# A change to a kernel

A Trainium2 kernel in Tile for eight cores. Each change is traced through the code before it is run; then its result is given, and at the end why.

## The inputs

From the reference program:

~~~python
kernel_name = 'mk_xattn_ffn_d1_seqx_r2_0ca223'
~~~

The reference program's inputs, by name, type and shape, before any split over the cores:

~~~text
x: bfloat16 [4, 1024, 1024]
ctx_1024: bfloat16 [4, 1024, 512]
L0_xattn_in_proj_w: bfloat16 [1024, 512]
L0_xattn_conv_w: bfloat16 [1024, 4]
L0_xattn_conv_b: bfloat16 [1024]
L0_xattn_x_proj_w: bfloat16 [64, 1024]
L0_xattn_dt_proj_w: bfloat16 [1024, 32]
L0_xattn_dt_proj_b: bfloat16 [1024]
L0_xattn_A_log: bfloat16 [1024, 16]
L0_xattn_D: bfloat16 [1024]
L0_ffn_W_base: bfloat16 [1024, 1024]
L0_ffn_b_base: bfloat16 [1024]
L0_ffn_W_router: bfloat16 [8, 1024]
L0_ffn_A_w: bfloat16 [8, 8, 1024]
L0_ffn_B_w: bfloat16 [8, 1024, 8]
~~~

## The kernel

This version passes the check below. Parts that the changes do not touch are left out, as marked.

~~~python
from contextlib import ExitStack
from concourse import mybir, bass
from concourse.libnrt import PhysicalAddress, get_dma_mask_from_physical, logical_to_physical_core_id
AF = mybir.ActivationFunctionType
ALU = mybir.AluOpType
ET = mybir.EngineType
bf = mybir.dt.bfloat16
f32 = mybir.dt.float32
CHUNKS = [512, 256, 256]
STARTS = [0, 512, 768]
L = 1024
P = 128
def input_shard_spec():
    b = ("core_a", "core_b")
    return {
        "x": (b, None, None),
        "ctx_1024": (b, None, None),
        "L0_xattn_in_proj_w": ("hbm", None),
        "L0_xattn_conv_w": ("hbm", None),
        "L0_xattn_conv_b": ("hbm",),
        "L0_xattn_x_proj_w": (None, "hbm"),
        "L0_xattn_dt_proj_w": ("hbm", None),
# ... lines 23 to 28 stand in the diff
        _body(ctx, tc, ins, outs)
def _body(ctx, tc, ins, outs):
    nc = tc.nc
    out = outs[0]
    x = ins["x"]
    NCH = len(CHUNKS)
    TM = max(CHUNKS)
    pid = nc.sync.partition_id()
    pid2 = nc.partition_id(engines={ET.SP, ET.Pool})
    hs = nc.sync.snap(pid % 2)
    hn = nc.sync.snap(1 - hs)
    hp_ = nc.tensor.snap(nc.tensor.partition_id() % 2)
    cst = ctx.enter_context(tc.sbuf_pool(name="cst", bufs=1))
    pa = ctx.enter_context(tc.sbuf_pool(name="pa", bufs=4))
    ph = ctx.enter_context(tc.sbuf_pool(name="ph", bufs=6))
    pc = ctx.enter_context(tc.sbuf_pool(name="pc", bufs=1))
    pw = ctx.enter_context(tc.sbuf_pool(name="pw", bufs=1))
    p2 = ctx.enter_context(tc.sbuf_pool(name="p2", bufs=2))
    psd = ctx.enter_context(tc.psum_pool(name="psd", bufs=2))
    psy = ctx.enter_context(tc.psum_pool(name="psy", bufs=2))
    psm = ctx.enter_context(tc.psum_pool(name="psm", bufs=2))
    def mm(out, lhsT, rhs, start, stop):
        nc.tensor.matmul(out, lhsT=lhsT, rhs=rhs, start=start, stop=stop, skip_group_check=True)
    wz = ph.tile([P, 512], bf, name="wz", tag="h")
    nc.vector.memset(wz[:], 0.0)
    wact = cst.tile([P, 2], f32, name="wact")
    nc.vector.memset(wact[:], 0.0)
    def pe_warm(n):
        wp = psm.tile([P, 512], f32, name="wp", tag="m")
        for _ in range(n):
            mm(wp[:], wz[:, 0:P], wz[:], True, True)
    def pe_dummy(n):
        wp = psm.tile([P, 512], f32, name="wd", tag="m")
        for _ in range(n):
            mm(wp[:, 0:256], wz[:, 0:P], wz[:, 0:256], True, True)
    def act_table(func):
        nc.scalar.activation(out=wact[:, 1:2], in_=wact[:, 0:1], func=func)
    ident = cst.tile([P, P], bf, name="ident")
    nc.gpsimd.memset(ident[:], 1.0)
    nc.gpsimd.affine_select(out=ident[:], in_=ident[:], pattern=[[1, P]], compare_op=ALU.is_equal,
                            fill=0.0, base=0, channel_multiplier=-1)
    ones = cst.tile([P, P], bf, name="ones")
    nc.vector.memset(ones[:], 1.0 / 1024.0)
    mhalf = cst.tile([P, 1], f32, name="mhalf")
    nc.vector.memset(mhalf[:], -0.5)
    al16 = cst.tile([P, 4, 16], bf, name="al16")
    nc.scalar.dma_start(out=al16[:], in_=ins["L0_xattn_A_log"][:, :].rearrange("(j p) n -> p j n", p=P))
    ipn = ph.tile([P, 4, 512], bf, name="ipn", tag="h")
    nc.sync.dma_start(out=ipn[:], in_=ins["L0_xattn_in_proj_w"][:, :].rearrange("(j p) d -> p j d", p=P))
    ctxT = pw.tile([P, 8, L], bf, name="ctxT", tag="wt")
    ctxn = [ph.tile([P, 4, 512], bf, name="ctxn0", tag="h"), ctxT[:, 4:6, :].rearrange("p a (b c) -> p (a b) c", c=512)]
    def ctx_load(g, n=1):
        nc.sync.dma_start(out=ctxn[g // 2][:, (g % 2) * 2:(g % 2) * 2 + 2 * n, :],
                          in_=ins["ctx_1024"][0, g * 256:(g + n) * 256, :].rearrange("(j p) d -> p j d", p=P))
    ctx_load(0)
# ... lines 84 to 90 stand in the diff
    cb16 = cst.tile([P, 4], bf, name="cb16")
    nc.sync.dma_start(out=cb16[:], in_=ins["L0_xattn_conv_b"][:].rearrange("(j p) -> p j", p=P))
    xpn = p2.tile([64, 512], bf, name="xpn", tag="ot")
    nc.sync.dma_start(out=xpn[:], in_=ins["L0_xattn_x_proj_w"][:, :])
    dtn = cst.tile([P, 4, 32], bf, name="dtn")
    nc.sync.dma_start(out=dtn[:], in_=ins["L0_xattn_dt_proj_w"][:, :].rearrange("(j p) r -> p j r", p=P))
    db16 = cst.tile([P, 4], bf, name="db16")
    nc.sync.dma_start(out=db16[:], in_=ins["L0_xattn_dt_proj_b"][:].rearrange("(j p) -> p j", p=P))
    D16 = cst.tile([P, 4], bf, name="D16")
    nc.sync.dma_start(out=D16[:], in_=ins["L0_xattn_D"][:].rearrange("(j p) -> p j", p=P))
    sz = cst.tile([P, 4, L], bf, name="sz")
    for j in range(4):
        nc.sync.dma_start(out=sz[:, j, :], in_=x[0, bass.ds(hs * 512 + j * P, P), :])
# ... lines 104 to 109 left out
    zreg = [nc.dram_tensor(f"zt{i}", [ZR + 2048], bf) for i in range(4)]
    zts = [zreg[k] for k in ZMAP]
    cds = nc.dram_tensor("cds", [16, L], bf)
    def zfill(i):
        nc.sync.dma_start(out=zreg[i][0:ZR].rearrange("(p f) -> p f", p=P), in_=zer)
    xnat = cst.tile([P, 4, 1024], bf, name="xnat")
    blk = 0
    blkof = {}
    for c in range(NCH):
# ... lines 119 to 122 left out
    def xnat_load(c, k):
        r0 = STARTS[c] + k * 128
        rows = bass.ds(hs * (CHUNKS[c] // 2) + r0, 128)
        b = blkof[(c, k)]
        nc.sync.dma_start(out=xnat[:, b, 0:512], in_=x[0, rows, bass.ds(hs * 512, 512)])
        nc.sync.dma_start(out=xnat[:, b, 512:1024], in_=x[0, rows, bass.ds(hn * 512, 512)])
    cbf = cst.tile([P, 4], f32, name="cbf")
    dbf = cst.tile([P, 4], f32, name="dbf")
# ... lines 131 to 133 left out
    Af = cst.tile([P, 4, 16], f32, name="Af")
    def a_prep():
        nc.scalar.activation(out=Af[:], in_=al16[:], func=AF.Exp)
        nc.vector.tensor_scalar(out=Af[:], in0=Af[:], scalar1=-1.0, scalar2=None, op0=ALU.mult)
    def evac(eng, out, in_):
        if eng == "A":
            nc.scalar.activation(out=out, in_=in_, func=AF.Copy)
        else:
            nc.vector.tensor_copy(out=out, in_=in_)
    nc.vector.tensor_scalar(out=cw16[:], in0=cw16[:], scalar1=0.5, scalar2=None, op0=ALU.mult)
    cdg = cst.tile([P, 16, P], bf, name="cdg")
    nc.gpsimd.affine_select(out=cdg[:], in_=cw16[:].rearrange("p j k -> p (j k)").unsqueeze(2).to_broadcast([P, 16, P]),
                            pattern=[[0, 16], [1, P]], compare_op=ALU.is_equal, fill=0.0, base=0, channel_multiplier=-1)
    nc.gpsimd.affine_select(out=cbd, in_=cb16[:].unsqueeze(2).to_broadcast([P, 4, P]),
                            pattern=[[0, 4], [1, P]], compare_op=ALU.is_equal, fill=0.0, base=0, channel_multiplier=-1)
    Ddg = cst.tile([P, 4, P], bf, name="Ddg")
    nc.gpsimd.affine_select(out=Ddg[:], in_=D16[:].unsqueeze(2).to_broadcast([P, 4, P]),
                            pattern=[[0, 4], [1, P]], compare_op=ALU.is_equal, fill=0.0, base=0, channel_multiplier=-1)
    ipT = cst.tile([P, 4, 512], bf, name="ipT")
    def ip_tr():
        pts = [psm.tile([P, 512], bf, name="pti", tag="m") for _ in range(2)] + [psy.tile([P, 512], bf, name="pti", tag="y") for _ in range(2)]
        for dk in range(4):
            for j in range(4):
                nc.tensor.transpose(pts[dk][:, j * P:(j + 1) * P], ipn[:, j, dk * P:(dk + 1) * P], ident[:])
            evac("A" if dk % 2 else "D", ipT[:, dk, :], pts[dk][:])
    def ctx_tr(g, e0, e1, pool=psm, tag="m"):
        for d2 in range(2):
            pt = pool.tile([P, 2, 2, P], bf, name="pt2", tag=tag)
            for d in range(2):
                dk = d2 * 2 + d
                for j in range(2):
                    nc.tensor.transpose(pt[:, d, j, :], ctxn[g // 2][:, (g % 2) * 2 + j, dk * P:(dk + 1) * P], ident[:])
            evac(e1 if d2 else e0, ctxT[:, d2 * 2:d2 * 2 + 2, g * 256:(g + 1) * 256], pt[:].rearrange("p d j t -> p d (j t)"))
    xpT = cst.tile([P, 4, 64], bf, name="xpT")
    dtT = cst.tile([32, 512], bf, name="dtT")
    def small_tr():
        pt = psd.tile([P, 4, 64], bf, name="pt3", tag="db")
        for j in range(4):
            nc.tensor.transpose(pt[:, j, :], xpn[:, j * P:(j + 1) * P], ident[0:64, 0:64])
        evac("A", xpT[:], pt[:])
        pt = psd.tile([32, 512], bf, name="pt4", tag="db")
        for j in range(4):
            nc.tensor.transpose(pt[:, j * P:(j + 1) * P], dtn[:, j, :], ident[:])
        evac("A", dtT[:], pt[:])
    zst = cst.tile([P, 4, 2, 6], f32, name="zst")
    zmv = cst.tile([P, 4, 2], f32, name="zmv")
    zrs = cst.tile([P, 4], f32, name="zrs")
    znb = cst.tile([P, 4], f32, name="znb")
    def z_stats(js):
        for j in js:
            for k in range(2):
                nc.vector.bn_stats(out=zst[:, j, k, :], in_=sz[:, j, k * 512:(k + 1) * 512])
            nc.vector.bn_aggr(out=zmv[:, j, :], in_=zst[:, j, :, :])
    def z_fin():
        nc.vector.tensor_scalar(out=zrs[:], in0=zmv[:, :, 1], scalar1=1e-5, scalar2=None, op0=ALU.add)
        nc.gpsimd.tensor_tensor(out=zrs[:], in0=zrs[:], in1=mhalf[:, 0:1].to_broadcast([P, 4]), op=ALU.pow)
    def z_fin2():
        nc.vector.scalar_tensor_tensor(out=znb[:], in0=zmv[:, :, 0], scalar=-1.0, in1=zrs[:], op0=ALU.mult, op1=ALU.mult)
    def z_silu(js):
        for j in js:
# ... lines 194 to 213 stand in the diff
        dpa = PhysicalAddress.from_phys(dphys)
        return dict(pid=dpa.pnc, routing_id=dpa.rid, dma_engine_mask=get_dma_mask_from_physical(arm.pa.phys, dphys))
    S = [dict() for _ in range(NCH)]
    u = cst.tile([P, 4, L], bf, name="u")
    xT = cst.tile([P, 8, 512], bf, name="xT")
    XI, XD, DU, DG = {}, {}, {}, {}
    def fe_alloc(g):
        XI[g] = xin = ph.tile([P, 4, 515], bf, name="xin", tag="h")
        if g == 0:
            nc.gpsimd.memset(xin[:, :, 0:3], 0.0)
        else:
            nc.gpsimd.tensor_copy(out=xin[:, :, 0:3], in_=halo[:])
    HL = cst.tile([P, 4, 16], bf, name="HL")
    HL0 = cst.tile([P, 16], bf, name="HL0")
    halo = cst.tile([P, 4, 3], bf, name="halo")
    def fe_in(g, o, N, ets, engs):
        c0 = g * 512
        for et in ets:
            pi = psm.tile([P, N], f32, name="pi", tag="m")
            for dk in range(4):
                mm(pi[:], ipT[:, dk, et * P:(et + 1) * P], ctxT[:, dk, c0 + o:c0 + o + N], dk == 0, dk == 3)
            evac(engs[et % 2], XI[g][:, et, 3 + o:3 + o + N], pi[:])
    IN = {}
    def fe_in0(hf, q, pool, tag, eng=None):
        o = hf * 256
        t = pool.tile([P, 2, 256], f32, name="pi0", tag=tag)
        for e in range(2):
            et = q * 2 + e
            for dk in range(4):
                mm(t[:, e, :], ipT[:, dk, et * P:(et + 1) * P], ctxT[:, dk, o:o + 256], dk == 0 and e == 0, False)
# ... lines 244 to 246 left out
    def fe_in0e(hf, q, eng):
        o = hf * 256
        evac(eng, XI[0][:, q * 2:q * 2 + 2, 3 + o:259 + o], IN[hf, q][:])
    TH = {}
    def fe_conv0(hf, q):
        o = hf * 256
        TH[hf, q] = t = psy.tile([P, 2, 256], f32, name="pv0", tag="y")
        for e in range(2):
            et = q * 2 + e
            mm(t[:, e, :], cbd[:, et, :], half, e == 0, False)
            for k in range(4):
                mm(t[:, e, :], cdg[:, et * 4 + k, :], XI[0][:, et, o + k:o + k + 256], False, False)
# ... lines 259 to 262 left out
    def fe_u0(hf, q):
        o = hf * 256
        nc.vector.scalar_tensor_tensor(out=u[:, q * 2:q * 2 + 2, o:o + 256], in0=TH["t"][:, hf * 2 + q, :, :], scalar=1.0,
                                       in1=TH[hf, q][:], op0=ALU.add, op1=ALU.mult)
    def fe_dt0(hf, pool, tag):
        o = hf * 256
        tiles = [pool.tile([P, 2, 256], f32, name="pd0", tag=tag) for _ in range(2)]
        for et in range(4):
            pd = tiles[et // 2][:, et % 2, :]
            mm(pd, dtT[:, et * P:(et + 1) * P], XD[0][0:32, o:o + 256], et % 2 == 0, False)
            mm(pd, dtT[:, et * P:(et + 1) * P], xdr[0:32, o:o + 256], False, False)
# ... lines 274 to 278 left out
    def fe_conv_pe(g, ets):
        for et in ets:
            PV[et] = pv = psm.tile([P, 512], f32, name="pv", tag="m")
            for k in range(4):
                mm(pv[:], cdg[:, et * 4 + k, :], XI[g][:, et, k:k + 512], k == 0, k == 3)
    def fe_conv_act(g, ets):
        c0 = g * 512
        for et in ets:
            nc.scalar.activation(out=u[:, et, c0:c0 + 512], in_=PV[et][:], func=AF.Silu, scale=2.0, bias=cbf[:, et:et + 1])
    def fe_xd(g, o, N, eng, pool=psm, tag="m"):
        c0 = g * 512 + o
        px = pool.tile([64, N], f32, name="px", tag=tag)
        for et in range(4):
            mm(px[:], xpT[:, et, :], u[:, et, c0:c0 + N], et == 0, et == 3)
        if g not in XD:
            XD[g] = p2.tile([64, 512], bf, name="xd", tag="xd", bufs=1)
        evac(eng, XD[g][:, o:o + N], px[:])
    def fe_send(g, o, N, si):
        c0 = g * 512 + o
        for arm in tc.SwitchCoreId([ET.Pool], n=256):
            me = arm.logical % 8
            cc.remote_dma(xdr[:, c0:c0 + N], XD[g][:, o:o + N], remote_sem=sem_x[si], **dest(arm, me ^ 1))
    def fe_recv(g, o, N, si):
        c0 = g * 512 + o
        cc.wait_inc(sem_x[si], 16, acquire=[xdr[:, c0:c0 + N]])
    def fe_bsum(g, o=0, N=512):
        c0 = g * 512 + o
        nc.vector.tensor_tensor(out=xdr[32:64, c0:c0 + N], in0=XD[g][32:64, o:o + N], in1=xdr[32:64, c0:c0 + N], op=ALU.add)
    def fe_cst(g, o=0, N=512):
        c0 = g * 512 + o
        nc.sync.dma_start(out=cds[:, c0:c0 + N], in_=xdr[48:64, c0:c0 + N])
    def fe_c0(hf):
        o = hf * 256
        if hf == 0:
            S[0]["Cb"] = pc.tile([P, 16, 512], bf, name="Cb", tag="Cb0")
        for n in range(0, 16, 8):
            nc.sync.dma_start(out=S[0]["Cb"][:, n:n + 8, o:o + 256], in_=cds[n:n + 8, o:o + 256].unsqueeze(0).to_broadcast([P, 8, 256]))
    def fe_c(cs):
        for c in cs:
            T, cc0 = CHUNKS[c], STARTS[c]
            S[c]["Cb"] = Cb = pc.tile([P, 16, T], bf, name="Cb", tag=["Cb0", "Cb1", "Cb0"][c])
            q = 2048 // T
            for n in range(0, 16, q):
                nc.sync.dma_start(out=Cb[:, n:n + q, :], in_=cds[n:n + q, cc0:cc0 + T].unsqueeze(0).to_broadcast([P, q, T]))
    def fe_bdma(js):
        for j in js:
            dst = zts[j][0:P * 2049].rearrange("(p f) -> p f", f=2049)[:, 0:2048].rearrange("p (n t) -> n p t", t=P)[:, :, 0]
            nc.sync.dma_start(out=dst, in_=xdr[32:48, j * P:(j + 1) * P])
    def fe_bload(js):
        for j in js:
            DG[j] = dg = pc.tile([P, 2048], bf, name="dg", tag=f"dg{j % 6}")
            nc.sync.dma_start(out=dg[:], in_=zts[j][0:ZR].rearrange("(p f) -> p f", p=P))
# ... lines 331 to 346 left out
    def fe_dt_pe(g, ets):
        c0 = g * 512
        for et in ets:
            PV[et] = pd = psm.tile([P, 512], f32, name="pd", tag="m")
            mm(pd[:], dtT[:, et * P:(et + 1) * P], XD[g][0:32, :], True, False)
            mm(pd[:], dtT[:, et * P:(et + 1) * P], xdr[0:32, c0:c0 + 512], False, True)
# ... lines 353 to 362 left out
    def fe_xT(g, j0, eng, ets=range(4)):
        n = len(ets)
        pt = psm.tile([P, 2, n * P], bf, name="ptx", tag="m")
# ... lines 366 to 369 left out
    def fe_ac(c):
        if c > 0:
            c0 = STARTS[c]
            S[c]["ac"] = ac = p2.tile([P, 4, 16], f32, name="ac", tag="ac")
            nc.vector.tensor_tensor(out=ac[:], in0=Af[:], in1=dl[:, :, c0:c0 + 1].to_broadcast([P, 4, 16]), op=ALU.mult)
            nc.scalar.activation(out=ac[:], in_=ac[:], func=AF.Exp)
    def sc_alloc(c):
        S[c]["yg"] = pw.tile([P, 2, 4, CHUNKS[c] // 2], bf, name="yg", tag=f"yg{c}")
    PIECES = []
# ... lines 379 to 384 left out
    NP = len(PIECES)
# ... lines 386 to 423 left out
    def p_late_carry():
        for et in range((HL_FROM + 3) // 4):
            n1 = min(16, (HL_FROM - et * 4) * 4)
            nc.vector.tensor_tensor(out=hp_tile(512, et)[:, 0:n1], in0=S[1]["ac"][:, et, 0:n1], in1=HL[:, et, 0:n1], op=ALU.mult)
# ... lines 428 to 431 left out
    def p_db(i, hf):
# ... lines 433 to 437 left out
        for b in range(2):
            nA = n0 + hf * hn_ + b * per
            for j in range(nb):
                mm(db[:, b * per:(b + 1) * per, j * P:(j + 1) * P], xT[:, t0 // P + j, et * P:(et + 1) * P],
                   DG[t0 // P + j][:, nA * P:(nA + per) * P], j == 0, False)
            if t0 > 0:
                mm(db[:, b * per:(b + 1) * per, 0:1], ident[:], HP[(t0, et)][:, nA:nA + per].unsqueeze(2), False, True)
    def p_ts(i, hf):
        c, et, n0, nn, t0, T = PIECES[i]
        hn_, db = nn // 2, DB[i, hf]
        nc.vector.tensor_tensor_scan(
            out=HT[i][:, hf * hn_:(hf + 1) * hn_, :].rearrange("p n t -> p (n t)"),
            data0=AT[i][:, hf * hn_:(hf + 1) * hn_, :].rearrange("p n t -> p (n t)"),
            data1=db[:].rearrange("p n t -> p (n t)"), initial=0.0, op0=ALU.mult, op1=ALU.add)
    def p_mul(i, hf=None):
# ... lines 453 to 456 left out
        eng.tensor_tensor(out=h[:, a:b, :], in0=h[:, a:b, :], in1=S[c]["Cb"][:, n0 + a:n0 + b, t0 - STARTS[c]:t0 - STARTS[c] + T], op=ALU.mult)
    def p_sum(i):
        if not 0 <= i < NP:
            return
        c, et, n0, nn, t0, T = PIECES[i]
        if n0 == 0:
            PY[(t0, et)] = py = psy.tile([P, T], f32, name="py", tag="y")
            mm(py[:], Ddg[:, et, :], u[:, et, t0:t0 + T], True, False)
        py = PY[(t0, et)]
        for n in range(nn):
            mm(py[:], ident[:], HT[i][:, n, :], False, n0 + n == 15)
    def gate_aps(i):
# ... lines 469 to 471 left out
        return (S[c]["yg"][:, a0:a1, et, :], PY[(t0, et)][:].rearrange("p (a t) -> p a t", t=h),
                sz[:, et, t0:t0 + T].rearrange("p (a t) -> p a t", t=h))
    def p_gate(i):
        if not 0 <= i < NP:
            return
        c, et, n0, nn, t0, T = PIECES[i]
        if n0 + nn < 16:
            return
        yg, py, z = gate_aps(i)
        if c == 0 and et < 3:
            evac("A", yg, py)
        else:
            nc.vector.tensor_tensor(out=yg, in0=py, in1=z, op=ALU.mult)
    def p_gate_z(i):
        yg, py, z = gate_aps(i)
        nc.gpsimd.tensor_tensor(out=yg, in0=yg, in1=z, op=ALU.mult)
    def ysl(c, i, t0, t1):
        if i < 4:
            return S[c]["yg"][:, bass.ds(hp_, 1), i, t0:t1].rearrange("p a t -> p (a t)")
        return ya[c][:, i - 4, t0:t1]
    def y_send(c):
        yg = S[c]["yg"]
# ... lines 494 to 516 stand in the diff
            nc.sync.dma_start(out=ran[8:72, q * 512:(q + 1) * 512],
                              in_=ins["L0_ffn_A_w"][:, :, bass.ds(hv * 512, 512)].rearrange("e r d -> (e r) d"))
        WS["bwn"] = bwn = stg[:, 1024:1536].rearrange("p (o e r) -> p o e r", o=8, e=8)
        for e in range(8):
            for q, hv in ((0, hs), (1, hn)):
                nc.sync.dma_start(out=bwn[:, q * 4:(q + 1) * 4, e, :],
                                  in_=ins["L0_ffn_B_w"][e, bass.ds(hv * 512, 512), :].rearrange("(j p) r -> p j r", p=P))
# ... lines 524 to 563 stand in the diff
            pp = psm.tile([P, 4, P], f32, name="pp", tag="m")
            for i in range(4):
                mm(pp[:, i, :], xnat[:, b, (g * 4 + i) * P:(g * 4 + i + 1) * P], ident[:], i == 0, False)
# ... lines 567 to 580 stand in the diff
        f = F[(c, k)]
        f["ra"] = ra = p2.tile([P, 75], f32, name="ra", tag="ra", bufs=1)
        f["nm"] = nm = ra[:, 72:73]
        f["va"] = va = p2.tile([P, 2], f32, name="va", tag="va")
        f["rs"] = va[:, 1:2]
        f["lc"] = lc = p2.tile([P, 72], f32, name="lc", tag="lc", bufs=1)
        f["m8"] = m8 = p2.tile([P, 8], f32, name="m8", tag="m8")
        f["gw"] = gw = p2.tile([P, 8], f32, name="gw", tag="gw")
        return [
            lambda: nc.vector.tensor_copy(out=ra[:], in_=f["pr"][:]),
            lambda: nc.vector.scalar_tensor_tensor(out=va[:, 0:1], in0=nm, scalar=ra[:, 73:74], in1=ra[:, 74:75], op0=ALU.mult, op1=ALU.add),
            lambda: nc.vector.scalar_tensor_tensor(out=lc[:], in0=CSb[:], scalar=nm, in1=ra[:, 0:72], op0=ALU.mult, op1=ALU.add),
# ... lines 593 to 595 left out
    def ffn_rs(c, k):
        f = F[(c, k)]
        nc.gpsimd.tensor_tensor(out=f["rs"], in0=f["va"][:, 0:1], in1=mhalf[:], op=ALU.pow)
    def ffn_exp(c, k):
        f = F[(c, k)]
        nc.scalar.activation(out=f["gw"][:], in_=f["gw"][:], func=AF.Exp, scale=f["rs"])
    def ffn_g(c, k, g):
        WT = WTH["w"]
        f = F[(c, k)]
        if g == 0:
            f["t1"] = p2.tile([P, 1024], bf, name="t1", tag="t1", bufs=1)
        po = psm.tile([P, 512], f32, name="po", tag="m")
        for i in range(8):
            mm(po[:], f["x2"][:, i, :], WT[:, i, g * 512:(g + 1) * 512], i == 0, i == 7)
        nc.scalar.activation(out=f["t1"][:, g * 512:(g + 1) * 512], in_=po[:], func=AF.Copy, scale=f["rs"])
    def ffn_b(c, k):
# ... lines 612 to 621 stand in the diff
            lambda: nc.vector.scalar_tensor_tensor(out=hg[:, 0:64].rearrange("p (e r) -> p e r", r=8), in0=lc[:, 8:72].rearrange("p (e r) -> p e r", r=8),
# ... lines 623 to 631 stand in the diff
        b = blkof[(c, k)]
        if 0 in halves:
            f["ot"] = p2.tile([P, 1024], bf, name="ot", tag="ot")
        ot = f["ot"]
        for g in halves:
            po = psm.tile([P, 512], f32, name="po2", tag="m")
            mm(po[:], ident[:], xnat[:, b, g * 512:(g + 1) * 512], True, False)
            for i in range(4):
                mm(po[:, i * P:(i + 1) * P], ysl(c, g * 4 + i, k * P, (k + 1) * P), ident[:], False, False)
            if eng == "A":
                mm(po[:], ident[:], f["t1"][:, g * 512:(g + 1) * 512], False, False)
            mm(po[:], f["aug"][:], Bw[:, g * 512:(g + 1) * 512], False, True)
            if eng == "A":
                evac("A", ot[:, g * 512:(g + 1) * 512], po[:])
# ... lines 646 to 655 stand in the diff
        pog = [psm.tile([P, 512], f32, name="pog0", tag="m"), psy.tile([P, 512], f32, name="pog1", tag="y")]
        pp = [psm.tile([P, 4, P], f32, name="pp", tag="m") for _ in range(2)]
        def pp_y(g):
            for i in range(4):
                mm(pp[g][:, i, :], ident[:], ysl(c, g * 4 + i, k * P, (k + 1) * P), False, i == 3)
        def por_y(g):
            for i in range(4):
                mm(por[g][:, i * P:(i + 1) * P], ysl(c, g * 4 + i, k * P, (k + 1) * P), ident[:], False, False)
        for g in range(2):
            for i in range(4):
                mm(pp[g][:, i, :], xnat[:, b, (g * 4 + i) * P:(g * 4 + i + 1) * P], ident[:], i == 0, False)
            if g == 0:
                pp_y(0)
        for g in range(2):
            mm(por[g][:], ident[:], xnat[:, b, g * 512:(g + 1) * 512], True, False)
        por_y(0)
        evac("A", x2[:, 0:4, :], pp[0][:])
        nc.vector.tensor_tensor(out=sq[:, 0:4, :], in0=x2[:, 0:4, :], in1=x2[:, 0:4, :], op=ALU.mult)
        for i in range(4):
            mm(pog[0][:], x2[:, i, :], WT[:, i, 0:512], i == 0, False)
        pp_y(1)
        evac("A", x2[:, 4:8, :], pp[1][:])
        nc.vector.tensor_tensor(out=sq[:, 4:8, :], in0=x2[:, 4:8, :], in1=x2[:, 4:8, :], op=ALU.mult)
        por_y(1)
        ffn_pr(c, k)
        for j, op in enumerate(ffn_a(c, k)):
            op()
            if j == 3:
                ffn_rs(c, k)
        for i in range(4, 8):
            mm(pog[0][:], x2[:, i, :], WT[:, i, 0:512], False, i == 7)
        for i in range(8):
            mm(pog[1][:], x2[:, i, :], WT[:, i, 512:1024], i == 0, i == 7)
        ffn_exp(c, k)
        for op in ffn_b(c, k):
            op()
        t1 = p2.tile([P, 1024], bf, name="t1", tag="t1", bufs=1)
        f["ot"] = ot = p2.tile([P, 1024], bf, name="ot", tag="ot")
        ffn_aug(c, k)
        for g in range(2):
            mm(por[g][:], f["aug"][:], Bw[:, g * 512:(g + 1) * 512], False, True)
        for g in range(2):
            nc.scalar.activation(out=t1[:, g * 512:(g + 1) * 512], in_=pog[g][:], func=AF.Copy, scale=f["rs"])
            nc.vector.tensor_tensor(out=ot[:, g * 512:(g + 1) * 512], in0=por[g][:], in1=t1[:, g * 512:(g + 1) * 512], op=ALU.add)
            o_send(c, k, [g], 3 + g)
    def o_send(c, k, halves=(0, 1), si=None):
        Tt = CHUNKS[c] // 2
        for arm in tc.SwitchCoreId([ET.Pool], n=256):
            me = arm.logical % 8
            bb, hh = me // 2, me % 2
            r0 = STARTS[c] + hh * Tt + k * P
            for q in halves:
                col = (q ^ hh) * 512
                cc.remote_dma(gat[bb, r0:r0 + P, col:col + 512], F[(c, k)]["ot"][:, q * 512:(q + 1) * 512],
                              remote_sem=sem_o[blkof[(c, k)] if si is None else si], **dest(arm, 0))
    def store(c, k):
        Tt, c0 = CHUNKS[c] // 2, STARTS[c]
        with tc.If(pid2 == 0):
            ge = gat[:, c0:c0 + 2 * Tt, :].rearrange("b (h t) d -> b h t d", h=2)[:, :, k * P:(k + 1) * P, :]
            oe = out[:, c0:c0 + 2 * Tt, :].rearrange("b (h t) d -> b h t d", h=2)[:, :, k * P:(k + 1) * P, :]
            cc.wait_inc(sem_o[blkof[(c, k)]], 2 * (4 * 16 + 4 * 8), acquire=[gat[:, c0 + h * Tt + k * P:c0 + h * Tt + (k + 1) * P, :] for h in range(2)])
            for h in range(2):
                nc.sync.dma_start(out=oe[:, h], in_=ge[:, h])
    def store_half(c, g, si):
        Tt, c0 = CHUNKS[c] // 2, STARTS[c]
        with tc.If(pid2 == 0):
            r = [(slice(c0 + h * Tt, c0 + (h + 1) * Tt), slice((g ^ h) * 512, (g ^ h) * 512 + 512)) for h in range(2)]
            cc.wait_inc(sem_o[si], 4 * 16 + 4 * 8, acquire=[gat[:, a, b] for a, b in r])
            for a, b in r:
                nc.sync.dma_start(out=out[:, a, b], in_=gat[:, a, b])
    LAG = 3
    hooks, mid = {}, {}
    def at(i, *fs):
# ... lines 729 to 735 stand in the diff
                if not D:
                    D["l"] = mk(c, k)
                for j in js:
                    D["l"][j]()
# ... lines 740 to 768 stand in the diff
    at(2, lambda: p_mul(1), lambda: fe_xT(0, 2, "A", [1, 2, 3]))
    at(3, lambda: ctx_tr(2, "A", "A"), lambda: ctx_tr(3, "A", "A"))
    after(3, 0, lambda: z_stats([2]))
# ... lines 772 to 807 stand in the diff
        casts()
        ctx_tr(0, "D", "A")
        ctx_tr(1, "D", "A", psy, "y")
        fe_alloc(0)
        small_tr()
        fe_in0(0, 0, psm, "m", "D")
        fe_in0(0, 1, psm, "m", "A")
        z_stats([0])
        th_alloc()
        fe_conv0(0, 0)
        fe_conv0(0, 1)
# ... lines 819 to 824 left out
        fe_xd(0, 0, 256, "D", psy, "y")
        fe_send(0, 0, 256, 0)
# ... lines 827 to 831 left out
        fe_recv(0, 0, 256, 0)
# ... lines 833 to 837 left out
        fe_bsum(0, 0, 256)
        fe_cst(0, 0, 256)
# ... lines 840 to 843 left out
        sc_alloc(0)
# ... lines 845 to 855 left out
        fe_xd(0, 256, 256, "A")
        fe_send(0, 256, 256, 1)
# ... lines 858 to 863 left out
        fe_recv(0, 256, 256, 1)
# ... lines 865 to 872 left out
        fe_bsum(0, 256, 256)
        fe_cst(0, 256, 256)
        fe_c0(1)
        p_db(1, 1)
        fe_du(0, 256, 256, [0])
        act_table(AF.Exp)
        fe_xT(0, 2, "A", [0])
        ac0 = p_late0()
        p_ts(1, 1)
        p_carry(1)
        p_late0b(ac0)
        p_exp(2)
# ... lines 885 to 891 stand in the diff
                p_scan(i, 0)
                for f in mid.get((i, 0), []):
                    f()
            if 2 < i < NP:
                p_carry(i - 1)
                p_mul(i - 1)
            if i == NP - 1:
                p_mul(i, 0)
            for k in sums(i):
                p_sum(k)
            if i < NP:
# ... lines 903 to 905 left out
            if i == NP - 1:
                p_mul(i, 1)
            for k in sums(i):
                p_gate(k)
# ... lines 910 to 915 left out
        y_send(2)
        store(1, 0)
# ... lines 918 to 920 left out
~~~

## The check

Each version is built for the chip and then run in the instruction-level simulator with its race detector on. The run must end, and the outputs must be finite and agree with the reference within bounds. A version can fail by a data race, a semaphore race, a deadlock, NaN or inf, wrong values, a read of memory that it has not written, or a refusal by the build. The simulator fills memory that was never written with NaN and refuses most reads of bytes that still belong to an earlier tile. Tile gives a tile its slot at its first write; tiles of one tag take their slots in the order in which the code first writes them, while other ready work may be reordered; a deadlock over slots is found when the kernel is built.

## Change 1, to the kernel above

~~~diff
--- before.py
+++ after.py
@@ -23,6 +23,7 @@
         "L0_xattn_dt_proj_b": ("hbm",),
         "L0_xattn_A_log": ("hbm", None),
         "L0_xattn_D": ("hbm",),
+        "L0_ffn_W_base": (None, ("core_a", "core_b", "hbm")),
     }
 def kernel(tc, ins, outs):
     with ExitStack() as ctx:
@@ -84,7 +85,8 @@
     cw16 = cst.tile([P, 4, 4], bf, name="cw16")
     nc.sync.dma_start(out=cw16[:], in_=ins["L0_xattn_conv_w"][:, :].rearrange("(j p) k -> p j k", p=P))
     ctx_load(1)
-    Bw = cst.tile([66, 1024], bf, name="Bw")
+    Bw = cst.tile([73, 1024], bf, name="Bw")
+    WR = cst.tile([P, 8, 74], bf, name="WR")
     dl = cst.tile([P, 4, L], bf, name="dl")
     cbd, half = dl[:, 2, 512:1024].rearrange("p (j e) -> p j e", e=P), dl[:, 3, 512:768]
     nc.vector.memset(half, 0.5)
@@ -194,20 +196,21 @@
             nc.scalar.activation(out=sz[:, j, :], in_=sz[:, j, :], func=AF.Silu, scale=zrs[:, j:j + 1], bias=znb[:, j:j + 1])
     xdr = cst.tile([64, L], bf, name="xdr")
     ya = [cst.tile([P, 4, CHUNKS[c] // 2], bf, name=f"ya{c}") for c in range(NCH)]
+    wd = nc.dram_tensor("wd", [P, 8, 1152], bf)
+    scr = nc.dram_tensor("scr", [NCH, 2], bf)
     gat = nc.dram_tensor("gat", [4, L, 1024], bf)
     WTH = {}
     def wt_alloc():
-        WTH["w"] = WT = pw.tile([P, 8, 1098], bf, name="WT", tag="wt")
-        nc.gpsimd.memset(WT[:, :, 1096:1097], -1.0 / 1024.0)
-        nc.gpsimd.memset(WT[:, :, 1097:1098], 1.0 / 1024.0)
+        WTH["w"] = pw.tile([P, 8, 1024], bf, name="WT", tag="wt")
     CSb = cst.tile([P, 72], f32, name="CSb")
     nsend = 2 * sum(c // 256 for c in CHUNKS)
     cc = ctx.enter_context(tc.collective(
         replica_groups=[list(range(8))],
-        shared_outs=[xdr[:], gat[:, :, :]] + [t[:] for t in ya], sems=3 + 2 * NCH + 2))
+        shared_outs=[xdr[:], gat[:, :, :], wd[:, :, :]] + [t[:] for t in ya], sems=4 + 2 * NCH + 2))
     sem_x = cc.sems[0:3]
     sem_y = cc.sems[3:3 + NCH]
-    sem_o = cc.sems[3 + NCH:]
+    sem_o = cc.sems[3 + NCH:-1]
+    sem_w = cc.sems[-1]
     def dest(arm, peer):
         me = arm.logical % 8
         dphys = logical_to_physical_core_id(arm.logical - me + peer, arm.node_id_4 & 1, trn_type="TRN2")
@@ -494,23 +497,43 @@
         for arm in tc.SwitchCoreId([ET.Pool], n=256):
             me = arm.logical % 8
             cc.remote_dma(ya[c][:], yg[:, 1 - me % 2, :, :], remote_sem=sem_y[c], **dest(arm, me ^ 1))
+    def y_recv(c):
+        cc.wait_inc(sem_y[c], 16, acquire=[ya[c][:]])
+        nc.sync.dma_start(out=scr[c:c + 1, :], in_=ya[c][0:1, 0, 0:2])
     WS = {}
-    def w_load(jp):
-        WS[jp] = wn = pw.tile([P, 2, 1024], bf, name="wn", tag="wn")
-        r = bass.ds((hs if jp < 2 else hn) * 512 + (jp % 2) * 256, 256)
-        for q, hv in ((0, hs), (1, hn)):
-            nc.sync.dma_start(out=wn[:, :, q * 512:(q + 1) * 512],
-                              in_=ins["L0_ffn_W_base"][r, bass.ds(hv * 512, 512)].rearrange("(j p) d -> p j d", p=P))
-    def w_tr(jp, k2):
+    wst = pw.tile([P, 2176], bf, name="wst", tag="wn")
+    wraw, wmine = wst[:, 0:1024].rearrange("p (o d) -> p o d", d=P), wst[:, 1024:2176]
+    colsel = cst.tile([P, 8, 8], bf, name="colsel")
+    def w_load():
+        nc.sync.dma_start(out=wraw, in_=ins["L0_ffn_W_base"][:, :].rearrange("(o p) d -> p o d", p=P))
+    def w_init():
+        nc.gpsimd.memset(wmine[:, 1024:1152], 0.0)
+        nc.gpsimd.memset(colsel[:], 0.0)
+        nc.gpsimd.memset(colsel[:].rearrange("p a b -> p (a b)")[:, ::9], 1.0)
+    def w_tr():
+        pt = psm.tile([P, 8, P], bf, name="ptw", tag="m")
+        for o in range(8):
+            nc.tensor.transpose(pt[:, o, :], wraw[:, o, :], ident[:])
+        evac("A", wmine[:, 0:1024], pt[:].rearrange("p o d -> p (o d)"))
+    def w_sum():
+        ps = psm.tile([8, P], f32, name="pcs", tag="m")
+        for o in range(8):
+            mm(ps[:], colsel[:, o, :], wmine[:, o * P:(o + 1) * P], o == 0, o == 7)
+        evac("A", wmine[0:8, 1024:1152], ps[:])
+    def w_send():
+        WS["inc"] = cc.remote_dma_broadcast_einops(wd[:, :, :], wmine, remote_sem=sem_w, repeat="R p f -> S p R f")
+    def w_recv():
         WT = WTH["w"]
-        wn = WS[jp]
-        pt = psm.tile([P, 4, 256], bf, name="ptw", tag="m")
-        for k in range(4):
-            for j in range(2):
-                nc.tensor.transpose(pt[:, k, j * P:(j + 1) * P], wn[:, j, (k2 * 4 + k) * P:(k2 * 4 + k + 1) * P], ident[:])
-        evac("A", WT[:, k2 * 4:k2 * 4 + 4, jp * 256:(jp + 1) * 256], pt[:])
+        cc.wait_inc(sem_w, WS["inc"], acquire=[wd[:, :, :]])
+        for kq, kv in ((0, hs), (1, hn)):
+            for oq, ov in ((0, hs), (1, hn)):
+                nc.sync.dma_start(out=WT[:, kq * 4:kq * 4 + 4, oq * 512:oq * 512 + 512],
+                                  in_=wd[:, bass.ds(kv * 4, 4), bass.ds(ov * 512, 512)])
+        for oq, ov in ((0, hs), (1, hn)):
+            nc.sync.dma_start(out=Bw[65:73, oq * 512:oq * 512 + 512].rearrange("r (o f) -> r o f", f=P),
+                              in_=wd[bass.ds(ov * 4, 4), :, 1024:1152].rearrange("o r f -> r o f"))
     def wr_load():
-        stg = pw.tile([P, 2048], bf, name="stg", tag="wn")
+        stg = pw.tile([P, 2176], bf, name="stg", tag="wn")
         WS["ran"] = ran = stg[0:72, 0:1024]
         for q, hv in ((0, hs), (1, hn)):
             nc.sync.dma_start(out=ran[0:8, q * 512:(q + 1) * 512], in_=ins["L0_ffn_W_router"][:, bass.ds(hv * 512, 512)])
@@ -524,40 +547,28 @@
         for q, hv in ((0, hs), (1, hn)):
             nc.sync.dma_start(out=Bw[64:65, q * 512:(q + 1) * 512], in_=ins["L0_ffn_b_base"][bass.ds(hv * 512, 512)].unsqueeze(0))
     def wr_tr():
-        WT, ran = WTH["w"], WS["ran"]
+        ran = WS["ran"]
         pt = psm.tile([P, 8, 72], bf, name="ptr", tag="m")
         for k in range(8):
             nc.tensor.transpose(pt[:, k, :], ran[:, k * P:(k + 1) * P], ident[0:72, 0:72])
-        evac("A", WT[:, :, 1024:1096], pt[:])
+        evac("A", WR[:, :, 0:72], pt[:])
+        nc.gpsimd.memset(WR[:, :, 72:73], -1.0 / 1024.0)
+        nc.gpsimd.memset(WR[:, :, 73:74], 1.0 / 1024.0)
     def wb_tr():
         bwn = WS["bwn"]
         pt = psm.tile([64, 8, P], bf, name="ptb", tag="m")
         for ob in range(8):
             nc.tensor.transpose(pt[:, ob, :], bwn[:, ob, :, :].rearrange("p e r -> p (e r)"), ident[:])
         nc.scalar.activation(out=Bw[0:64, :], in_=pt[:].rearrange("p a b -> p (a b)"), func=AF.Copy, scale=2.0)
-    def w_cs(g):
-        WT = WTH["w"]
-        if g == 2:
-            pcs = psm.tile([P, 72], f32, name="pcs2", tag="m")
-            for k in range(8):
-                mm(pcs[:], ones[:], WT[:, k, 1024:1096], k == 0, k == 7)
-            nc.scalar.activation(out=CSb[:], in_=pcs[:], func=AF.Copy, scale=1024.0)
-            return
-        if g == 0:
-            WS["cs"] = p2.tile([1, 1024], bf, name="cs", tag="ot")
-        cs = WS["cs"]
-        pcs = psm.tile([P, 512], f32, name="pcs", tag="m")
+    def wr_sum():
+        pcs = psm.tile([P, 72], f32, name="pcs2", tag="m")
         for k in range(8):
-            mm(pcs[:], ones[:], WT[:, k, g * 512:(g + 1) * 512], k == 0, k == 7)
-        nc.scalar.activation(out=cs[:, g * 512:(g + 1) * 512], in_=pcs[0:1, :], func=AF.Copy, scale=1024.0)
-        if g == 1:
-            nc.sync.dma_start(out=Bw[65:66, :], in_=cs[:])
+            mm(pcs[:], ones[:], WR[:, k, 0:72], k == 0, k == 7)
+        nc.scalar.activation(out=CSb[:], in_=pcs[:], func=AF.Copy, scale=1024.0)
     F = {}
     def ffn_x2(c, k):
         b = blkof[(c, k)]
         f = F[(c, k)] = {}
-        if k == 0:
-            cc.wait_inc(sem_y[c], 16, acquire=[ya[c][:]])
         f["x2"] = x2 = p2.tile([P, 8, P], bf, name="x2", tag="x2", bufs=1)
         f["sq"] = sq = p2.tile([P, 8, P], bf, name="sq", tag="sq", bufs=1)
         for g in range(2):
@@ -567,14 +578,13 @@
             for i in range(4):
                 mm(pp[:, i, :], ident[:], ysl(c, g * 4 + i, k * P, (k + 1) * P), False, i == 3)
             evac("A", x2[:, g * 4:(g + 1) * 4, :], pp[:])
-        nc.gpsimd.tensor_tensor(out=sq[:], in0=x2[:], in1=x2[:], op=ALU.mult)
+            nc.scalar.activation(out=sq[:, g * 4:(g + 1) * 4, :], in_=pp[:], func=AF.Square)
     def ffn_pr(c, k):
-        WT = WTH["w"]
         f = F[(c, k)]
         x2, sq = f["x2"], f["sq"]
         f["pr"] = pr = psm.tile([P, 75], f32, name="pr", tag="m")
         for i in range(8):
-            mm(pr[:, 0:74], x2[:, i, :], WT[:, i, 1024:1098], i == 0, False)
+            mm(pr[:, 0:74], x2[:, i, :], WR[:, i, :], i == 0, False)
         for i in range(8):
             mm(pr[:, 74:75], sq[:, i, :], ones[:, 0:1], False, i == 7)
     def ffn_a(c, k):
@@ -612,10 +622,10 @@
         f = F[(c, k)]
         gw, m8, lc, rs, nm = f["gw"], f["m8"], f["lc"], f["rs"], f["nm"]
         gs = p2.tile([P, 1], f32, name="gs", tag="gs")
-        f["hg"] = hg = p2.tile([P, 66], bf, name="hg", tag="hg", bufs=1)
+        f["hg"] = hg = p2.tile([P, 73], bf, name="hg", tag="hg", bufs=1)
         return [
             lambda: nc.vector.scalar_tensor_tensor(out=gw[:], in0=lc[:, 0:8], scalar=m8[:, 1:2], in1=gw[:], op0=ALU.is_ge, op1=ALU.mult, accum_out=gs[:]),
-            lambda: nc.vector.tensor_tensor(out=hg[:, 65:66], in0=nm, in1=rs, op=ALU.mult),
+            lambda: nc.vector.tensor_tensor(out=hg[:, 65:73], in0=nm.to_broadcast([P, 8]), in1=rs.to_broadcast([P, 8]), op=ALU.mult),
             lambda: nc.vector.reciprocal(out=gs[:], in_=gs[:]),
             lambda: nc.vector.memset(hg[:, 64:65], 1.0),
             lambda: nc.vector.tensor_tensor(out=gs[:], in0=gs[:], in1=rs, op=ALU.mult),
@@ -623,9 +633,9 @@
                                                    scalar=gs[:, 0:1], in1=gw[:].unsqueeze(2).to_broadcast([P, 8, 8]), op0=ALU.mult, op1=ALU.mult)]
     def ffn_aug(c, k):
         f = F[(c, k)]
-        pg = psm.tile([66, P], bf, name="pg", tag="m")
+        pg = psm.tile([73, P], bf, name="pg", tag="m")
         nc.tensor.transpose(pg[:], f["hg"][:], ident[:])
-        f["aug"] = aug = p2.tile([66, P], bf, name="aug", tag="aug")
+        f["aug"] = aug = p2.tile([73, P], bf, name="aug", tag="aug")
         evac("A", aug[:], pg[:])
     def ffn_out(c, k, eng, halves=(0, 1)):
         f = F[(c, k)]
@@ -646,10 +656,10 @@
             else:
                 nc.vector.tensor_tensor(out=ot[:, g * 512:(g + 1) * 512], in0=po[:], in1=f["t1"][:, g * 512:(g + 1) * 512], op=ALU.add)
     def ffn_tail(c, k):
+        cc.wait_inc(sem_y[c], 16, acquire=[ya[c][:]])
         WT = WTH["w"]
         b = blkof[(c, k)]
         f = F[(c, k)] = {}
-        cc.wait_inc(sem_y[c], 16, acquire=[ya[c][:]])
         f["x2"] = x2 = p2.tile([P, 8, P], bf, name="x2", tag="x2", bufs=1)
         f["sq"] = sq = p2.tile([P, 8, P], bf, name="sq", tag="sq", bufs=1)
         por = [psd.tile([P, 512], f32, name="por", tag="db") for _ in range(2)]
@@ -729,7 +739,7 @@
         hooks.setdefault(i, []).extend(fs)
     def after(i, hf, *fs):
         mid.setdefault((i, hf), []).extend(fs)
-    def ffn_steps(s0, c, k, fast=False):
+    def ffn_steps(s0, c, k):
         A, B = {}, {}
         def run(D, mk, *js):
             def go():
@@ -740,29 +750,15 @@
             return go
         at(s0, lambda: ffn_x2(c, k))
         at(s0 + 1, lambda: ffn_pr(c, k))
-        if not fast:
-            after(s0 + 2, 0, run(A, ffn_a, 0, 1, 3))
-            after(s0 + 2, 1, run(A, ffn_a, 2), lambda: ffn_rs(c, k))
-            after(s0 + 3, 0, run(A, ffn_a, 4))
-            after(s0 + 3, 1, run(A, ffn_a, 5))
-            at(s0 + 3, lambda: ffn_g(c, k, 0), lambda: ffn_exp(c, k))
-            after(s0 + 4, 0, run(B, ffn_b, 0, 1))
-            after(s0 + 4, 1, run(B, ffn_b, 2, 3))
-            at(s0 + 4, lambda: ffn_g(c, k, 1))
-            after(s0 + 5, 0, run(B, ffn_b, 4, 5))
-            at(s0 + 5, lambda: ffn_aug(c, k))
-            at(s0 + 6, lambda: ffn_out(c, k, "A"))
-            at(s0 + 7, lambda: o_send(c, k))
-        else:
-            after(s0 + 2, 0, run(A, ffn_a, 0, 1, 3))
-            after(s0 + 2, 1, run(A, ffn_a, 2, 4, 5), lambda: ffn_rs(c, k))
-            at(s0 + 2, lambda: ffn_g(c, k, 0), lambda: ffn_exp(c, k))
-            after(s0 + 3, 0, run(B, ffn_b, 0, 1, 2, 3))
-            after(s0 + 3, 1, run(B, ffn_b, 4, 5))
-            at(s0 + 3, lambda: ffn_g(c, k, 1))
-            after(s0 + 4, 0, lambda: ffn_aug(c, k))
-            at(s0 + 4, lambda: ffn_out(c, k, "A"))
-            at(s0 + 5, lambda: o_send(c, k))
+        after(s0 + 2, 0, run(A, ffn_a, 0, 1, 3))
+        after(s0 + 2, 1, run(A, ffn_a, 2, 4, 5), lambda: ffn_rs(c, k))
+        at(s0 + 2, lambda: ffn_g(c, k, 0), lambda: ffn_exp(c, k))
+        after(s0 + 3, 0, run(B, ffn_b, 0, 1, 2, 3))
+        after(s0 + 3, 1, run(B, ffn_b, 4, 5))
+        at(s0 + 3, lambda: ffn_g(c, k, 1))
+        after(s0 + 4, 0 if s0 + 4 < NP - 1 else 1, lambda: ffn_aug(c, k))
+        at(s0 + 4, lambda: ffn_out(c, k, "A"))
+        at(s0 + 5, lambda: o_send(c, k))
     HL_FROM = 15
     EXP_SKIP = {7, 12}
     after(2, 0, lambda: fe_du(0, 256, 256, [1, 2, 3]))
@@ -772,36 +768,35 @@
     after(3, 1, lambda: z_stats([3]), lambda: z_fin())
     after(4, 0, lambda: z_fin2())
     at(4, lambda: fe_alloc(1), lambda: fe_in(1, 0, 512, [0, 1], "AA"), *[lambda j=j: zfill(j) for j in range(4)])
-    at(5, lambda: fe_in(1, 0, 512, [2, 3], "AA"), lambda: xnat_load(0, 0))
-    at(6, lambda: fe_conv_pe(1, [0, 1]), lambda: wt_alloc(), lambda: wr_load())
+    at(5, lambda: fe_in(1, 0, 512, [2, 3], "AA"), lambda: w_tr(), lambda: xnat_load(0, 0))
+    at(6, lambda: fe_conv_pe(1, [0, 1]), lambda: wt_alloc())
     at(7, lambda: fe_conv_act(1, [0, 1]), lambda: z_silu([0, 1, 2, 3]))
-    at(8, lambda: fe_conv_pe(1, [2, 3]), lambda: fe_conv_act(1, [2, 3]), lambda: xnat_load(0, 1))
-    at(9, lambda: fe_xd(1, 0, 512, "A"), lambda: fe_send(1, 0, 512, 2), lambda: p_gate_z(1), lambda: p_gate_z(3), lambda: wr_tr())
-    at(10, lambda: wb_tr(), lambda: w_load(0), lambda: fe_recv(1, 0, 512, 2), lambda: fe_bsum(1), lambda: fe_bdma([4, 5, 6, 7]), lambda: fe_cst(1))
-    at(11, lambda: fe_dt_pe(1, [0, 1]), lambda: fe_bload([4, 5]), lambda: fe_c([1]), lambda: p_gate_z(7))
+    at(8, lambda: fe_conv_pe(1, [2, 3]), lambda: fe_conv_act(1, [2, 3]), lambda: w_sum(), lambda: w_send(), lambda: xnat_load(0, 1))
+    at(9, lambda: fe_xd(1, 0, 512, "A"), lambda: fe_send(1, 0, 512, 2), lambda: p_gate_z(1), lambda: p_gate_z(3), lambda: wr_load())
+    at(10, lambda: fe_recv(1, 0, 512, 2), lambda: fe_bsum(1), lambda: fe_bdma([4, 5, 6, 7]), lambda: fe_cst(1))
+    at(11, lambda: fe_dt_pe(1, [0, 1]), lambda: fe_bload([4, 5]), lambda: fe_c([1]), lambda: p_gate_z(7), lambda: w_recv())
     at(12, lambda: fe_dt_act(1, [0, 1]))
     at(13, lambda: fe_dt_pe(1, [2, 3]), lambda: fe_dt_act(1, [2, 3]))
     after(14, 0, lambda: fe_du(1, 0, 512))
     at(14, lambda: fe_xT(1, 0, "A"), lambda: fe_xT(1, 2, "A"), lambda: fe_ac(1), lambda: fe_ac(2))
     after(15, 1, lambda: p_late_carry())
-    at(15, lambda: w_tr(0, 0), lambda: w_tr(0, 1), lambda: w_load(1), lambda: sc_alloc(1), lambda: p_gate_z(11))
-    at(16, lambda: w_tr(1, 0), lambda: w_tr(1, 1), lambda: w_load(2))
-    at(17, lambda: w_tr(2, 0), lambda: w_tr(2, 1), lambda: w_load(3))
-    at(18, lambda: y_send(0))
-    at(18, lambda: w_cs(2))
-    at(19, lambda: w_tr(3, 0), lambda: w_tr(3, 1), lambda: xnat_load(1, 0))
-    at(20, lambda: w_cs(0), lambda: fe_bload([6, 7]), lambda: fe_c([2]))
-    at(21, lambda: w_cs(1))
+    at(15, lambda: sc_alloc(1), lambda: p_gate_z(11))
+    at(16, lambda: wr_tr())
+    at(17, lambda: wb_tr(), lambda: wr_sum())
+    at(18, lambda: y_send(0), lambda: y_recv(0))
+    at(19, lambda: fe_bload([6, 7]), lambda: fe_c([2]), lambda: xnat_load(1, 0))
     at(23, lambda: sc_alloc(2), lambda: xnat_load(2, 0))
-    at(26, lambda: y_send(1))
     ffn_steps(19, 0, 0)
-    ffn_steps(23, 0, 1, True)
-    ffn_steps(27, 1, 0, True)
-    at(28, lambda: store(0, 0))
-    at(30, lambda: store(0, 1))
+    ffn_steps(23, 0, 1)
+    at(26, lambda: y_send(1), lambda: y_recv(1), lambda: store(0, 0))
+    ffn_steps(27, 1, 0)
+    at(29, lambda: store(0, 1))
+    after(NP - 1, 1, lambda: p_sum(NP - 3), lambda: p_gate(NP - 3))
     with tc.manual_schedule(engines={ET.Activation, ET.Pool, ET.DVE, ET.PE, ET.SP}):
         act_table(AF.Exp)
         z_clear()
+        w_init()
+        w_load()
         pe_warm(8)
         a_prep()
         ip_tr()
@@ -885,7 +880,7 @@
         p_exp(3)
         p_exp(4)
         def sums(i):
-            return [i - LAG] if i < NP - 1 else [NP - 4, NP - 3] if i == NP - 1 else [NP - 2, NP - 1] if i == NP else []
+            return [i - LAG] if i < NP - 1 else [NP - 4] if i == NP - 1 else [NP - 2, NP - 1] if i == NP else []
         for i in range(2, NP + LAG):
             if i < NP:
                 p_clear(i + 3)
~~~

### Trace

1. Inventory.
- Spec: `L0_ffn_W_base` becomes `(None, ("core_a", "core_b", "hbm"))`, so each core holds [1024, 128].
- `Bw` grows to 73 rows; new tile `WR` [P, 8, 74].
- New DRAM tensors `wd` [P, 8, 1152] and `scr`; `WT` shrinks to 1024 columns and loses its memsets; 12 semaphores instead of 11.
- `y_recv`; `wst` under tag "wn"; `colsel`; `w_load`, `w_init`, `w_tr`, `w_sum`, `w_send`, `w_recv`; `stg` is 2176 wide.
- `wr_tr` fills `WR`; `w_cs` becomes `wr_sum`; the y wait leaves `ffn_x2`; `sq` comes from ScalarE.
- `hg`, `pg`, `aug` are 73 wide; the tail's wait moves up; every `ffn_steps` takes the fast form; hooks move; the sum of piece NP-3 moves.

2. Does the shard order match the core number? `x` is split over `("core_a", "core_b")`, and `o_send` uses `bb, hh = me // 2, me % 2`. Appending "hbm" gives index 2*bb + hh = me. Core r therefore holds input columns 128r to 128r+127.

3. Is the transposed block right? `wraw[p, o, d]` is W[128o+p, 128r+d]. The transpose puts it at `pt[d, o, p]`, so `wmine[d, 128o+p]` is W transposed for input block r. `pt` is 8*128*2 = 2048 bytes, one bank, bf16 in and out. After the broadcast `wd[d, r, output]` holds all blocks, if the einops `"R p f -> S p R f"` places the sender on R. The helper's body is not printed; the shape of `wd` matches that reading only.

4. Does `w_recv` keep the old order? Before, `WT` columns 0..511 were the hs half of outputs and k blocks 0..3 the hs half of inputs. Now for kq=0, oq=0: `wd[:, hs*4 .. +4, hs*512 .. +512]` goes to `WT[:, 0:4, 0:512]`; kq=1, oq=1 takes the hn blocks to `WT[:, 4:8, 512:1024]`. `xnat` has the same hs, hn order. Both sides are [P, 4, 512].

5. Column sums. `colsel` flat with `::9` over 64 gives 0, 9, ..., 63: eight elements, the diagonal. For o=0, `mm` adds the sum of `wmine[:, 0:128]` to row 0 and zero to other rows; o=4 hits row 4; o=7 row 7. `start` at o==0 clears the bits, the later seven add. Row o holds core r's partial sum for outputs 128o onward. The destination `Bw[65+r, oq*512+128o+f]` takes `wd[ov*4+o, r, 1024+f]`. `hg[:, 65:73]` repeats nm*rs eight times, so the matmul over rows 65..72 adds the eight partials. The old row was ones/1024 times 1024, the plain sum. The values agree to bf16 rounding.

6. Is any byte of `wmine` unwritten when sent? `w_init` zeroes columns 1024..1151 on all partitions, `w_sum` overwrites rows 0..7, `w_tr` fills 0..1023. `w_tr` runs at hook 5, `w_sum` and then `w_send` at 8. Complete. `wraw` is loaded by `w_load` at the start.

7. `Bw` rows: 0..63 by `wb_tr` (hook 17), 64 in `wr_load` (hook 9), 65..72 by `w_recv` (hook 11). First use is `ffn_out(0, 0)` at 23. `WR`: columns 0..71 and the two memsets at hook 16, read by `wr_sum` at 17 and `ffn_pr` at 20; `pr[:, 0:74]` matches 74 columns. `CSb` is written at 17, read at 21.

8. Slots of tag "wn" with one buffer: `wst` is first written at the start, `stg` at hook 9, after `w_send`'s read at 8. Could SP wait for ever in `wr_load`? It waits for the broadcast's source read, which hangs on hook 8 of PE, ScalarE and Pool. Nothing printed there needs an SP load behind `wr_load`. Tag "wt": `WT` has no write until `w_recv` at 11, and `ctxT` is last read by `fe_in` at hook 5. No cycle.

9. PSUM tag "m" with two slots. `fe_conv_pe(1, [0, 1])` holds both from hook 6 to 7; hook 6 then has only `wt_alloc`, which touches no PSUM. `fe_dt_pe(1, [0, 1])` holds both from 11 to 12; the added `w_recv` there is DMA only. At hook 8 `w_sum` comes after `fe_conv_act(1, [2, 3])`. `pr` stays from 20 to 21 with the other slot free. The slots rotate.

10. Semaphores. `sem_x` is 0..2, `sem_y` 3..5, `sem_o = cc.sems[9-3:-1]` is 6..10, five as before (indices 0, 1, 2, then 3 and 4 for the tail), `sem_w` is 11. Each `sem_y` keeps one wait: `y_recv(0)` at 18, `y_recv(1)` at 26, the tail for c=2. `WS["inc"]` is set at 8 before `w_recv` at 11.

11. Do the moved y waits still precede the reads? `ffn_x2(0, 0)` is at 19, after 18; `ffn_x2(1, 0)` at 27, after 26. The acquire names `ya[c][:]`, so the matmuls through `ysl` depend on it. Each `scr` row is written once and read by nobody.

12. Cross-core cycles. `y_send` precedes `y_recv` in both hooks, so both partners send before waiting. `store(0, 0)` at 26 needs every core's `o_send(0, 0)` at 19+5 = 24, and those need partner sends from 18. `store(0, 1)` at 29 needs `o_send(0, 1)` at 28, which needs work of 26 and before. All are earlier on the waiting core too. `w_recv` at 11 needs every core's hook 8; what `fe_recv` needs is sent at 9, before 10.

13. `ffn_steps` single-buffered tiles: for (0,0), x2 at 19, last `ffn_g` at 22, `ffn_out` at 23, and `ffn_x2(0, 1)` is appended after it at 23. (0,1) ends reading x2 at 26, and (1,0) starts at 27. Is `rs` ready for `ffn_g` at s0+2? `ffn_rs` is in `after(s0 + 2, 1)`; whether hooks run behind it lies in omitted lines, but Tile's tracked dependencies need only code order, and chunk (0,1) already used this order.

14. The ScalarE Square reads `pp`, fp32 PSUM, and writes SBUF bf16, which the Trainium skill's PSUM page allows ScalarE to do. It follows the Copy on the same queue. The earlier Pool op read `x2`; GpSimd has no PSUM operand now either. The memsets on Pool touch SBUF only.

15. The sum of NP-3. The printed steps suggest 4-state pieces for 512 and 8-state for 256, so NP would be 32, though that list is left out. `sums(31)` is [28], 29 moves to `after(31, 1)`, `sums(32)` is [30, 31]. `p_mul(29)` was issued at i=30. If the mid hooks of half 1 stand in lines 903-905, p_sum(28) precedes p_sum(29) and the gate follows. Each piece is summed once.

16. Space: per partition, "wt" falls 17568 to 16384, `WR` adds 1184, `colsel` 128, "wn" 256, and `hg` a few bytes; net growth is under half a KiB. The total cannot be formed.

17. Weighing: no printed line gives a fault. The riskiest access is the broadcast into `wd` and its read in `w_recv`; `cc.wait_inc(sem_w, WS["inc"], acquire=[wd[:, :, :]])` closes it, with the helper unseen. The reuse of `wst` by `stg` comes second. The forecast is a pass, with residual risk in the helper and in waits on SP.

Verdict before the run: it passes the check (chance of passing: 77 in 100).

### Result

The version passed the check.

## Why change 1 passed

A near version deadlocked:

~~~text
concourse.bass_interp.DeadlockException: Deadlock detected!
Tile stg_1750 (needed by I-1751, InstDMACopy from kernel.py::539) is waiting for a slot of tag 'wn' of pool 'pw' (bufs=1); all of that tag's slots are held by wst_200.
Tile ptw_1342 (needed by I-1343, InstMatmult from kernel.py::516) is waiting for a slot of tag 'm' of pool 'psm' (bufs=2); all of that tag's slots are held by pv_1331, pv_1336.
If the tiles on a line above must be live at the same time, raise bufs= for their tag or give some of them another tag.
Core 0, ins I-1344, InstMatmult from kernel.py::516 deadlocked waiting for instruction I-1343, InstMatmult from kernel.py::516 to start in instruction I-1344
[cut]
~~~

From that version to this one:

~~~diff
--- before.py
+++ after.py
@@ -769,6 +769,6 @@
     after(4, 0, lambda: z_fin2())
     at(4, lambda: fe_alloc(1), lambda: fe_in(1, 0, 512, [0, 1], "AA"), *[lambda j=j: zfill(j) for j in range(4)])
-    at(5, lambda: fe_in(1, 0, 512, [2, 3], "AA"), lambda: xnat_load(0, 0))
-    at(6, lambda: fe_conv_pe(1, [0, 1]), lambda: wt_alloc(), lambda: w_tr())
+    at(5, lambda: fe_in(1, 0, 512, [2, 3], "AA"), lambda: w_tr(), lambda: xnat_load(0, 0))
+    at(6, lambda: fe_conv_pe(1, [0, 1]), lambda: wt_alloc())
     at(7, lambda: fe_conv_act(1, [0, 1]), lambda: z_silu([0, 1, 2, 3]))
     at(8, lambda: fe_conv_pe(1, [2, 3]), lambda: fe_conv_act(1, [2, 3]), lambda: w_sum(), lambda: w_send(), lambda: xnat_load(0, 1))
~~~

The place most likely to break is the two-slot PSUM tag "m". `fe_conv_pe(1, [0, 1])` fills both slots with `pv` at hook 6. They become free only after `fe_conv_act(1, [0, 1])` at hook 7.

The near version ran `w_tr()` at hook 6, behind that call. Its message says `ptw_1342` waits for tag 'm', held by `pv_1331` and `pv_1336`. The other arm of the cycle is read from the code. ScalarE is listed in `tc.manual_schedule`, and its `evac("A", wmine[:, 0:1024], ...)` comes before the activations of hook 7. That copy needs the transposes, the transposes need a slot, and the slot needs those activations. The `stg_1750` line likely follows from this: `wst` cannot be released before `w_sum` and `w_send`, which come after the blocked work.

The passing version puts `w_tr()` in hook 5, after `fe_in(1, 0, 512, [2, 3], "AA")`. Each `pi` there is evacuated in its own loop trip, and `ptw` is evacuated inside `w_tr`, so both slots come free for `pv`. `w_sum()` at hook 8 likewise stands behind `fe_conv_act(1, [2, 3])`.

The rule, from the message and the code: a tile must not need a slot whose release lies, in an engine's fixed order, behind work that waits for that tile. Tile found the near cycle while building, so no program reached a chip.

The trace in hindsight. Two sentences are false, and neither changes the outcome. Step 11 says each `scr` row is written once, but `y_recv` is called only for chunks 0 and 1, so row 2 is never written, and nothing reads it. Step 12 says `o_send(0, 1)` at 28 needs work of 26 and before, but it needs `ffn_aug(0, 1)` and `ffn_out(0, 1)` of hook 27, which still come before `store(0, 1)` at 29. Step 9 decided it: it saw that `fe_conv_pe(1, [0, 1])` holds both "m" slots from hook 6 to 7, that hook 6 now adds no PSUM tile, and that `w_sum` follows the activations. It did not spell out that `w_tr` at hook 5 finds a free slot; the `pi` loop closes that.

Recounted and correct: 12 semaphores with `sem_o` at 6..10, 17568 and 16384 bytes, `sums(31)` as [28].

Step 3 guessed at the unseen broadcast helper, step 13 left the place of the half-1 hooks open, and step 15 rested on the left-out piece list and lines 903-905. The pass settles these doubts for the simulator, as well as step 8's doubt over `stg` reusing `wst`.

To carry over. When PSUM work is added to a hand-ordered hook under `tc.manual_schedule`, count the slots its tag still has at that point, and check that the slot the new tile needs is not released by an instruction queued behind the new tile's own evacuation.
